# A change to a kernel

A Trainium2 kernel in raw Bass. Each change is traced through the code before it is run; then its result is given, and at the end why.

## The inputs

The reference program's inputs, by name, type and shape:

~~~text
x: float32 [8, 256, 256]
ctx_768: float32 [8, 120, 192]
L0_attn_in_proj_weight: float32 [768, 256]
L0_attn_in_proj_bias: float32 [768]
L0_attn_out_proj_weight: float32 [256, 256]
L0_attn_out_proj_bias: float32 [256]
L0_xattn_Wq: float32 [256, 256]
L0_xattn_bq: float32 [256]
L0_xattn_Wk: float32 [192, 256]
L0_xattn_bk: float32 [256]
L0_xattn_Wv: float32 [192, 256]
L0_xattn_bv: float32 [256]
L0_ffn_gate_w: float32 [256, 8]
L0_ffn_w1: float32 [8, 256, 1024]
L0_ffn_b1: float32 [8, 1024]
L0_ffn_w2: float32 [8, 1024, 256]
L0_ffn_b2: float32 [8, 256]
L1_attn_qw: float32 [256, 256]
L1_attn_kw: float32 [256, 256]
L1_attn_vw: float32 [256, 256]
L1_attn_ow: float32 [256, 256]
L1_xattn_w_q: float32 [256, 256]
L1_xattn_b_q: float32 [256]
L1_xattn_w_k: float32 [192, 256]
L1_xattn_b_k: float32 [256]
L1_xattn_w_v: float32 [192, 256]
L1_xattn_b_v: float32 [256]
L1_xattn_w_o: float32 [256, 256]
L1_xattn_b_o: float32 [256]
L1_ffn_gate_w: float32 [32, 256]
L1_ffn_w_gate_up: float32 [32, 256, 256]
L1_ffn_w_down: float32 [32, 128, 256]
L1_ffn_shared_w_gate_up: float32 [256, 256]
L1_ffn_shared_w_down: float32 [128, 256]
L2_attn_Wq: float32 [256, 256]
L2_attn_bq: float32 [256]
L2_attn_Wkd: float32 [256, 128]
L2_attn_bkd: float32 [128]
L2_attn_Wku: float32 [64, 512]
L2_attn_bku: float32 [512]
L2_attn_Wo: float32 [256, 256]
L2_attn_bo: float32 [256]
L2_xattn_W_d2v: float32 [256, 192]
L2_xattn_b_d2v: float32 [256]
L2_xattn_W_img: float32 [256, 256]
L2_xattn_b_img: float32 [256]
L2_xattn_W_txt: float32 [256, 256]
L2_xattn_b_txt: float32 [256]
L2_xattn_W_att0: float32 [128, 256]
L2_xattn_b_att0: float32 [128]
L2_xattn_W_att1: float32 [128, 256]
L2_xattn_b_att1: float32 [128]
L2_xattn_W_f1: float32 [1024, 512]
L2_xattn_b_f1: float32 [1024]
L2_xattn_W_f2: float32 [256, 1024]
L2_xattn_b_f2: float32 [256]
L2_ffn_Wq: float32 [512, 256]
L2_ffn_keys: float32 [4, 128, 2, 64]
L2_ffn_down_embed: float32 [4096, 256]
L2_ffn_up_embed: float32 [4096, 256]
L2_ffn_Wg: float32 [1024, 256]
L2_ffn_Wu: float32 [1024, 256]
L2_ffn_Wd: float32 [256, 1024]
L3_attn_in_proj_w: float32 [256, 512]
L3_attn_in_proj_b: float32 [512]
L3_attn_conv_w: float32 [256, 1, 3]
L3_attn_conv_b: float32 [256]
L3_attn_logit_a: float32 [256]
L3_attn_ssm_b: float32 [256]
L3_attn_ssm_c: float32 [256]
L3_attn_ssm_d: float32 [256]
L3_attn_out_proj_w: float32 [256, 256]
L3_attn_out_proj_b: float32 [256]
L3_attn_ln_w: float32 [256]
L3_attn_ln_b: float32 [256]
L3_xattn_Wq: float32 [256, 512]
L3_xattn_Wk: float32 [192, 512]
L3_xattn_Wv: float32 [192, 512]
L3_xattn_Wo: float32 [512, 256]
L3_xattn_bo: float32 [256]
L3_ffn_w1: float32 [256, 1024]
L3_ffn_b1: float32 [1024]
L3_ffn_w2: float32 [1024, 256]
L3_ffn_b2: float32 [256]
~~~

## The kernel

This version passes the check below. Parts that the changes do not touch are left out, as marked.

~~~python
import numpy as np
import concourse.bass as bass
from concourse import mybir
from contextlib import ExitStack
F32 = mybir.dt.float32
BF16 = mybir.dt.bfloat16
I32 = mybir.dt.int32
U32 = mybir.dt.uint32
ALU = mybir.AluOpType
ACT = mybir.ActivationFunctionType
AX = mybir.AxisListType
P = 128
B, SEQ, D = 8, 256, 256
T = B * SEQ
CTX, DC = 120, 192
DH = D // P
# ... lines 17 to 21 left out
        self.sem = handle
        self.base = 0
    def at(self, done, step=0, per=1):
        return self.base + step * per + done
class Chain:
    def __init__(self, eng, counts, step=0, per=0):
        self.eng, self.counts, self.step, self.per, self.n = eng, counts, step, per, 0
    def __call__(self, ins):
        self.n += 1
        ins.then_inc(self.counts.sem, 1)
        self.eng.wait_ge(self.counts.sem, self.counts.at(self.n, self.step, self.per))
def columns(*fields):
    at, out = 0, {}
# ... lines 35 to 39 left out
PACK = {
# ... lines 41 to 56 left out
    "L3x": columns(("wq", 2 * 512), ("wk", 2 * 512), ("wv", 2 * 512), ("wo", 4 * 256), ("bo", 2)),
}
CONST, CONST_N = columns(("ident", P), ("mean", P), ("cos", SEQ), ("sin", SEQ), ("eps", 1))
CONSTB, CONSTB_N = columns(("mask_same", P), ("mask_causal", P), ("mask_later", P), ("before", P), ("ones", P),
                           ("one", P))
HEADS16 = {
    "L0a": dict(kv="x", keys="same", mix=True),
    "L1a": dict(kv="x", keys="causal", rope=True),
    "L1x": dict(kv="c", keys="cross"),
    "L2a": dict(kv="lat", keys="causal"),
}
ATTENTION = {
    "L0x": dict(nkc=120, heads=1, hd=256, kv="c"),
# ... lines 70 to 78 stand in the diff
           "raised", "rounded", "floored", "shifts", "decay", "padded", "scanned", "gated", "summed", "bit_max",
           "bit_gmax", "bit_q", "bit_mm", "bit_lin", "fused", "fused_out", "qh_ready", "row_ready", "put",
           "x_even", "x_odd", "y_even", "y_odd", "y_done", "got_even", "got_odd", "got_head0", "got_head1",
           "got_head2", "got_head3", "zeroed", "filled", "ticked", "routed", "centred", "used", "dotted", *(f"tile{t}" for t in range(16)),
# ... lines 83 to 93 stand in the diff
CH = 512
NCH = T // CH
class Norm:
    def __init__(self, nc, c, name, y, ctx, out=None, fed=False):
        def sb(nm, shape):
            return ctx.enter_context(nc.sbuf_tensor(f"{name}_{nm}", shape, F32))
        self.fed = fed
        self.nc, self.c, self.y, self.out = nc, c, y, c.xT if out is None else out
        self.d2 = sb("d2", [P, 2, DH, CH])
        self.r, self.r2, self.t = sb("root", [P, 2, CH]), sb("square", [P, 2, CH]), sb("newton", [P, 2, CH])
    def cols(self, t, n):
        return t[:, :, n * CH:(n + 1) * CH]
# ... lines 106 to 108 left out
        s, nc, ps = self.c.sig, self.nc, self.c.psum
# ... lines 110 to 128 left out
    def act(self, act):
        s, nc, ps = self.c.sig, self.nc, self.c.psum
        nc.scalar.preload_act_table_set("natural_log_exp_and_others")
        for i in range(NCH + 1):
# ... lines 133 to 139 left out
            if n >= 0:
# ... lines 141 to 144 left out
                nc.scalar.activation(root, ps[:, self.banks(n)[1], :], ACT.Ln, bias=self.c.eps).then_inc(s["ln_ready"].sem, 1)
# ... lines 146 to 150 left out
        s, nc, ps = self.c.sig, self.nc, self.c.psum
        V = nc.vector
# ... lines 153 to 191 left out
def attention_stage(nc, c, name):
    a = ATTENTION[name]
    s = c.sig
    heads, hd, nkc, kv = a["heads"], a["hd"], a["nkc"], a["kv"]
    DV = heads * hd
    CT = DV // P
    wide = hd > P
    HB = 1 if wide else max(hd, 32)
    G = CT if wide else heads * HB // P
    PERG = 1 if wide else P // HB
    NH = 1 if wide else 2
    U = heads // NH
    mask = a.get("mask")
    causal = mask == "mask_causal"
    same = mask == "mask_same"
    mix = a.get("mix")
    rope = a.get("rope")
    ctx_keys = kv == "c"
    KTOK = CTX if ctx_keys else SEQ
    VT = 1 if ctx_keys else 2
    KN = CTX if ctx_keys else P
    KR = {"x": (P, P), "c": (P, DC - P), "lat": (64,)}[kv]
    KCH, KCHN = (B * CTX // 2, 2) if ctx_keys else (CH, NCH)
    w = c.w[name]
    bias = "bq" in w
    out_bias = "bo" in w
    out_proj = "wo" in w
    scale = float(hd) ** -0.5
    UP = 2 * U
    first = (0, P) if causal else (0, nkc)
    width = (P, nkc) if causal else (nkc, nkc)
    SC = first[1] + width[1]
    def tiles(qt):
        if same:
            return [(0, qt)]
        if causal:
            return [(kt * P, kt) for kt in range(qt + 1)]
        return [(0, 0)]
    def blocks():
        for i in range(NH):
            slot = 0
            for qt in range(2):
                for col, vt in tiles(qt):
                    yield i, qt, col, vt, slot
                    slot += 1
    NS = max(b[4] for b in blocks()) + 1
    def head_rows(u, i):
        h = u * 2 + i
        return h, h // PERG, slice(HB * (h % PERG), HB * (h % PERG) + HB)
    with ExitStack() as ctx:
        def sb(nm, shape, dt=F32, where=ctx):
            return where.enter_context(nc.sbuf_tensor(f"{name}_{nm}", shape, dt))
        Q = sb("Q", [P, G, T])
        K = sb("K", [P, G, B * KTOK])
        V = sb("V", [P, B * VT, DV])
        ps = c.psum
# ... lines 248 to 250 left out
        with ExitStack() as part:
            lat = sb("lat", [64, 1, T], F32, part) if kv == "lat" else None
            l2 = sb("l2", [64, 2, 2, CH], F32, part) if kv == "lat" else None
            R = sb("R", [P, G, CH], F32, part) if rope else None
# ... lines 255 to 258 left out
            with nc.Block() as block:
# ... lines 260 to 277 left out
                        e.then_inc(s["permuted"].sem, 1)
# ... lines 279 to 283 left out
                                pool.wait_ge(s["rope_mul"].sem, s["rope_mul"].at(r + 1, n, 2))
                                o = buf[:, :, bass.ds(n * CH, CH)]
                                nc.gpsimd.tensor_tensor(o, o, R[:, :, :], ALU.add).then_inc(s["rope_add"].sem, 1)
# ... lines 287 to 290 left out
                        pe.wait_ge(s["permuted"].sem, s["permuted"].at(1))
# ... lines 292 to 294 left out
                                pe.wait_ge(s["rope_mul"].sem, s["rope_mul"].at(r, n, 2))
# ... lines 296 to 298 left out
                                mm.then_inc(s["rope_proj"].sem, 1)
# ... lines 300 to 302 left out
                                pe.wait_ge(s["q_evac"].sem, s["q_evac"].at(g + 1 - G, n, G))
# ... lines 304 to 306 left out
                                pe.wait_ge(s["lat_ready"].sem, s["lat_ready"].at(0, n))
# ... lines 308 to 311 left out
                                mm.then_inc(s["lat_proj"].sem, 1)
                            pe.wait_ge(s["lat_ready"].sem, s["lat_ready"].at(NCH))
                        for n in range(KCHN):
                            for g in range(G):
                                pe.wait_ge(s["k_evac"].sem, s["k_evac"].at(g + 1 - G, n, G))
                                project("wk", ps[:, 4 + g, 0:KCH], ksrc, ktiles, g, n * KCH, KCH).then_inc(s["k_proj"].sem, 1)
                    if rope:
                        pe.wait_ge(s["rope_mul"].sem, s["rope_mul"].at(2 * NCH))
                    else:
                        pe.wait_ge(s["q_evac"].sem, s["q_evac"].at(G * NCH))
# ... lines 322 to 324 left out
                            pe.wait_ge(s["v_evac"].sem, s["v_evac"].at(t - 3))
# ... lines 326 to 328 left out
                        mm.then_inc(s["v_proj"].sem, 1)
                @block.scalar
                def _(act):
                    c.wait_weights(act, name)
                    if not rope:
                        with act.Fori(0, NCH) as n:
                            for g in range(G):
                                act.wait_ge(s["q_proj"].sem, s["q_proj"].at(g + 1, n, G))
                                nc.scalar.activation(Q[:, g, bass.ds(n * CH, CH)], ps[:, g, :], ACT.Identity,
                                                     bias=w["bq"][:, g:g + 1] if bias else 0.0).then_inc(s["q_evac"].sem, 1)
                    if kv == "lat":
                        with act.Fori(0, NCH // 2) as n:
                            for h in range(2):
                                act.wait_ge(s["lat_proj"].sem, s["lat_proj"].at(h + 1, n, 2))
                                for k in range(2):
                                    e = nc.scalar.activation(l2[:, h, k, :], ps[0:64, 4 + k, :], ACT.Gelu,
                                                             bias=w["bkd"][0:64, k:k + 1])
                                e.then_inc(s["lat_gelu"].sem, 1)
                @block.vector
                def _(dve):
                    c.wait_weights(dve, name)
                    if rope:
                        with dve.Fori(0, NCH) as n:
                            for r, buf in enumerate((Q, K)):
                                dve.wait_ge(s["rope_proj"].sem, s["rope_proj"].at(r + 1, n, 2))
                                dve.wait_ge(s["rope_add"].sem, s["rope_add"].at(r, n, 2))
# ... lines 355 to 362 left out
                                e.then_inc(s["rope_mul"].sem, 1)
                    else:
                        if kv == "lat":
                            with dve.Fori(0, NCH // 2) as n:
                                for h in range(2):
                                    dve.wait_ge(s["lat_gelu"].sem, s["lat_gelu"].at(h + 1, n, 2))
                                    nc.vector.tensor_tensor(lat[:, 0, bass.ds((2 * n + h) * CH, CH)], l2[:, h, 0, :], l2[:, h, 1, :],
                                                            ALU.add).then_inc(s["lat_ready"].sem, 1)
                        with dve.Fori(0, KCHN) as n:
                            for g in range(G):
                                dve.wait_ge(s["k_proj"].sem, s["k_proj"].at(g + 1, n, G))
# ... lines 374 to 378 left out
                                e.then_inc(s["k_evac"].sem, 1)
                    for t in range(B * VT):
                        dve.wait_ge(s["v_proj"].sem, s["v_proj"].at(t + 1))
                        if "bv" in w:
                            e = nc.vector.tensor_tensor(V[0:KN, t, :], ps[0:KN, t % 4, 0:DV], w["bv"][0:KN, :], ALU.add)
                        else:
                            e = nc.vector.tensor_copy(V[0:KN, t, :], ps[0:KN, t % 4, 0:DV])
                        e.then_inc(s["v_evac"].sem, 1)
            counts = dict(v_proj=B * VT, v_evac=B * VT, permuted=1 if mix else 0)
            if rope:
                counts.update(rope_proj=2 * NCH, rope_mul=2 * NCH, rope_add=2 * NCH)
            else:
                counts.update(q_proj=G * NCH, q_evac=G * NCH, k_proj=G * KCHN, k_evac=G * KCHN)
            if kv == "lat":
                counts.update(lat_proj=NCH, lat_gelu=NCH, lat_ready=NCH)
# ... lines 394 to 577 stand in the diff
            with nc.Block() as block:
                @block.tensor
                def _(pe):
                    def produce(n):
                        if n >= 2:
                            pe.wait_ge(s["y_ready"].sem, s["y_ready"].at(n - 1))
                        for o in range(DH):
                            for t in range(CT):
                                mm = nc.tensor.matmul(ps[:, 4 + 2 * (n % 2) + o, :], w["wo"][:, t * D + o * P:t * D + o * P + P],
                                                      AT[:, t, n * CH:(n + 1) * CH], start=(t == 0), stop=(t == CT - 1))
                        mm.then_inc(s["out_ready"].sem, 1)
                    norm.pe(pe, produce if out_proj else None)
# ... lines 590 to 593 left out
                def _(dve):
                    link = Chain(dve, s["dve_chain"])
                    def produce(n):
                        cols = slice(n * CH, (n + 1) * CH)
                        if out_proj:
                            dve.wait_ge(s["out_ready"].sem, s["out_ready"].at(n + 1))
# ... lines 600 to 615 left out
def heads_stage(nc, c, name):
    a = HEADS16[name]
    s, w, ps = c.sig, c.w[name], c.psum
    kv, keys, mix, rope = a["kv"], a["keys"], a.get("mix"), a.get("rope")
    ctx_keys = kv == "c"
    KTOK = CTX if ctx_keys else SEQ
    VT = 1 if ctx_keys else 2
    KN = CTX if ctx_keys else P
    KR = {"x": (P, P), "c": (P, DC - P), "lat": (64,)}[kv]
    KCH, KCHN = (B * CTX // 2, 2) if ctx_keys else (CH, NCH)
    bias, out_bias = "bq" in w, "bo" in w
    scale = float(HD) ** -0.5
    NT = T // P
    with ExitStack() as ctx:
        def sb(nm, shape, dt=F32, where=ctx):
            return where.enter_context(nc.sbuf_tensor(f"{name}_{nm}", shape, dt))
        Q = sb("Q", [P, G4, T])
        K = sb("K", [P, G4, B * KTOK])
        V = sb("V", [P, B * VT, HEADS * HP])
        AT = Q
# ... lines 636 to 641 left out
        with ExitStack() as part:
            lat = sb("lat", [64, 1, T], F32, part) if kv == "lat" else None
            l2 = sb("l2", [64, 2, 2, CH], F32, part) if kv == "lat" else None
            R = sb("R", [P, 2, DH, CH], F32, part) if rope else None
            Qc = sb("Qc", [P, DH, T], F32, part)
            Kc = sb("Kc", [P, DH, B * KTOK], F32, part)
# ... lines 648 to 650 left out
            items = [("q", n, CH) for n in range(NCH)], [("k", n, KCH) for n in range(KCHN)]
            if rope:
                items = [x for pair in zip(*items) for x in pair]
            else:
                items = items[0] + items[1]
# ... lines 656 to 658 left out
                    sp.wait_ge(s["rope_add"].sem, s["rope_add"].at(2 * n + (1 if kind == "q" else 2)))
# ... lines 660 to 667 left out
                    sp.wait_ge(s["q_clear"].sem, s["q_clear"].at(n // 2 + 1))
                else:
                    sp.wait_ge(s["k_clear"].sem, s["k_clear"].at(1))
# ... lines 671 to 673 left out
            with nc.Block() as block:
# ... lines 675 to 683 left out
                    sp.wait_ge(s["laid_q"].sem, s["laid_q"].at(64 * NCH))
                    sp.wait_ge(s["laid_k"].sem, s["laid_k"].at(64 * KCHN))
# ... lines 686 to 698 left out
                        e.then_inc(s["permuted"].sem, 1)
                    for n in range(2):
                        nc.gpsimd.memset(Q[:, :, n * T // 2:(n + 1) * T // 2], 0.0).then_inc(s["q_clear"].sem, 1)
                    pads = V[:, :, :].rearrange("p t (h d) -> p t h d", d=HP)
                    nc.gpsimd.memset(pads[:, :, :, HD:HD + 1], 1.0)
                    nc.gpsimd.memset(pads[:, :, :, HD + 1:HP], 0.0).then_inc(s["padded_v"].sem, 1)
# ... lines 705 to 707 left out
                                pool.wait_ge(s["rope_mul"].sem, s["rope_mul"].at(r + 1, n, 2))
                                nc.gpsimd.tensor_tensor(buf[:, :, n * CH:(n + 1) * CH], buf[:, :, n * CH:(n + 1) * CH], R[:, r, :, :], ALU.add)\
                                    .then_inc(s["rope_add"].sem, 1)
# ... lines 711 to 714 left out
                        pe.wait_ge(s["permuted"].sem, s["permuted"].at(1))
# ... lines 716 to 719 left out
                                    pe.wait_ge(s["rope_mul"].sem, s["rope_mul"].at(2 * n + r - 1))
# ... lines 721 to 723 left out
                                mm.then_inc(s["rope_proj"].sem, 1)
# ... lines 725 to 729 left out
                                    pe.wait_ge(s["q_evac"].sem, s["q_evac"].at(i - 3))
# ... lines 731 to 733 left out
                                pe.wait_ge(s["lat_ready"].sem, s["lat_ready"].at(0, n))
# ... lines 735 to 738 left out
                                mm.then_inc(s["lat_proj"].sem, 1)
                            pe.wait_ge(s["lat_ready"].sem, s["lat_ready"].at(NCH))
# ... lines 741 to 744 left out
                                    pe.wait_ge(s["k_evac"].sem, s["k_evac"].at(i - 3))
                                project("wk", ps[:, 4 + i % 4, 0:KCH], ksrc, ktiles, g, n * KCH, KCH).then_inc(s["k_proj"].sem, 1)
                    if rope:
                        pe.wait_ge(s["rope_mul"].sem, s["rope_mul"].at(2 * NCH - 1))
                    else:
                        pe.wait_ge(s["q_evac"].sem, s["q_evac"].at(DH * NCH))
# ... lines 751 to 753 left out
                            pe.wait_ge(s["v_evac"].sem, s["v_evac"].at(t - 3))
# ... lines 755 to 757 left out
                        mm.then_inc(s["v_proj"].sem, 1)
                @block.scalar
                def _(act):
                    c.wait_weights(act, name)
                    if not rope:
                        for n in range(NCH):
                            for g in range(DH):
                                i = DH * n + g
                                act.wait_ge(s["q_proj"].sem, s["q_proj"].at(i + 1))
                                nc.scalar.activation(Qc[:, g, n * CH:(n + 1) * CH], ps[:, i % 4, :], ACT.Identity,
                                                     bias=w["bq"][:, g:g + 1] if bias else 0.0).then_inc(s["q_evac"].sem, 1)
                    def latent():
                        for n in range(NCH):
                            act.wait_ge(s["lat_proj"].sem, s["lat_proj"].at(n + 1))
                            for k in range(2):
                                e = nc.scalar.activation(l2[:, n % 2, k, :], ps[0:64, 4 + k, :], ACT.Gelu,
                                                         bias=w["bkd"][0:64, k:k + 1])
                            e.then_inc(s["lat_gelu"].sem, 1)
# ... lines 776 to 780 left out
                    nc.vector.memset(K[:, :, :], -1.0).then_inc(s["k_clear"].sem, 1)
# ... lines 782 to 786 left out
                                dve.wait_ge(s["rope_proj"].sem, s["rope_proj"].at(r + 1, n, 2))
                                if n:
                                    dve.wait_ge(s["rope_add"].sem, s["rope_add"].at(2 * n + r - 1))
                                nc.vector.tensor_tensor(halves(buf[:, :, n * CH:(n + 1) * CH]), halves(ps[:, 4 * r:4 * r + DH, :]), cos, ALU.mult)
                                nc.vector.tensor_tensor(halves(R[:, r, :, :]), halves(ps[:, 4 * r + DH:4 * r + 2 * DH, :]), sin, ALU.mult)\
                                    .then_inc(s["rope_mul"].sem, 1)
# ... lines 793 to 795 left out
                                dve.wait_ge(s["lat_gelu"].sem, s["lat_gelu"].at(n + 1))
                                nc.vector.tensor_tensor(lat[:, 0, n * CH:(n + 1) * CH], l2[:, n % 2, 0, :], l2[:, n % 2, 1, :],
                                                        ALU.add).then_inc(s["lat_ready"].sem, 1)
# ... lines 799 to 801 left out
                                dve.wait_ge(s["k_proj"].sem, s["k_proj"].at(i + 1))
                                nc.vector.tensor_scalar(Kc[:, g, n * KCH:(n + 1) * KCH], ps[:, 4 + i % 4, 0:KCH], w["bk"][:, g:g + 1], None,
                                                        ALU.add).then_inc(s["k_evac"].sem, 1)
                    dve.wait_ge(s["padded_v"].sem, s["padded_v"].at(1))
                    for t in range(B * VT):
                        dve.wait_ge(s["v_proj"].sem, s["v_proj"].at(t + 1))
# ... lines 808 to 813 left out
                        e.then_inc(s["v_evac"].sem, 1)
# ... lines 815 to 834 left out
        NU = len(units)
# ... lines 836 to 861 left out
            MC = sb("MC", [P, 2, 4, HEADS * HP], F32, part)
# ... lines 863 to 890 left out
                            mm.then_inc(s["sc_done"].sem, 1)
                        else:
                            pe.wait_ge(s["mx_done"].sem, s["mx_done"].at((k + 1) * per_chunk))
# ... lines 894 to 897 left out
                            mm.then_inc(s["mt_done"].sem, 1)
                @block.vector
                def _(dve):
                    nc.vector.memset(MC[:, :, :, :], 0.0).then_inc(s["dve_chain"].sem, 1)
# ... lines 902 to 950 left out
                    def scores(u):
                        x, g = units[u]
                        if u:
                            pe.wait_ge(s["ex_done"].sem, s["ex_done"].at(u))
                        if mask_t:
                            mask_banks(0, mask_t)
                        for k0, kn, q0, qn, col in key_pairs(x):
                            for h in range(4):
                                mm = nc.tensor.matmul(ps[0:kn, h, col:col + qn], K[rows_of[h], g, k0:k0 + kn],
                                                      Q[rows_of[h], g, q0:q0 + qn], start=not mask_t, stop=True,
                                                      skip_group_check=True)
                        mm.then_inc(s["st_done"].sem, 1)
                    def values(u):
                        x, g = units[u]
                        pe.wait_ge(s["ex_done"].sem, s["ex_done"].at(u + 1))
                        if u >= 2:
                            pe.wait_ge(s["av_free"].sem, s["av_free"].at(u - 1))
                        for n, (k0, kn, q0, qn, col) in enumerate(key_pairs(x)):
                            vt = k0 // KN
                            o0 = n * P if keys == "causal" else col
                            for h in range(4):
                                hh = 4 * g + h
                                mm = nc.tensor.matmul(ps[rows_of[h], 4 + u % 2, o0:o0 + qn], V[0:kn, vt, hh * HP:(hh + 1) * HP],
                                                      PT[0:kn, u % 2, h, col:col + qn],
                                                      start=(n == 0 or keys != "causal"), stop=(n == 1 or keys != "causal"),
                                                      skip_group_check=True)
                        mm.then_inc(s["av_done"].sem, 1)
# ... lines 978 to 1054 left out
def moe_top1_stage(nc, c, ins):
    name = "L0f"
    s, w, ps = c.sig, c.w[name], c.psum
    E, F = 8, 1024
    FT = F // P
# ... lines 1060 to 1062 left out
    TILES = T // TILE + E - 1
# ... lines 1064 to 1066 left out
        def sb(nm, shape, dt=F32, where=ctx):
            return where.enter_context(nc.sbuf_tensor(f"{name}_{nm}", shape, dt))
# ... lines 1069 to 1208 left out
            def loop(eng, tile):
                with eng.Fori(0, TILES // 2) as n:
                    for k in range(2):
                        tile(n, k, False)
                tile(TILES // 2, 0, True)
# ... lines 1214 to 1245 left out
                    def turn(n, k):
                        pe.wait_ge(s[x_in[k % 2]].sem, s[x_in[k % 2]].at(16 * (k // 2 + 1), n, 16))
                        for q in range(TQ):
                            for j in range(DH):
                                mm = nc.tensor.transpose(ps[:, 4, j * TILE + q * P:j * TILE + q * P + P],
                                                         xe[:, k % 2, q, j * P:(j + 1) * P], c.ident)
                        mm.then_inc(s["turned"].sem, 1)
# ... lines 1253 to 1347 left out
def fixed_ffn_stage(nc, c, ins):
# ... lines 1349 to 1351 left out
    FT = F // P
    with ExitStack() as ctx:
        def sb(nm, shape, dt=F32):
            return ctx.enter_context(nc.sbuf_tensor(f"{name}_{nm}", shape, dt))
# ... lines 1356 to 1360 left out
        VL = 5
# ... lines 1362 to 1452 left out
def ssm_stage(nc, c, ins):
    name = "L3a"
    s, w, ps = c.sig, c.w[name], c.psum
    with ExitStack() as ctx:
        Y = ctx.enter_context(nc.sbuf_tensor(f"{name}_Y", [P, DH, T], F32))
        work = ctx.enter_context(ExitStack())
        def sb(nm, shape, dt=F32):
            return work.enter_context(nc.sbuf_tensor(f"{name}_{nm}", shape, dt))
# ... lines 1461 to 1467 left out
        VL = SCAN + 1
        def loop(eng, body):
            with eng.Fori(0, B // 2 - 1) as n:
                for h in range(2):
                    body(2 * n + h, h, True)
            for h in range(2):
                body(B - 2 + h, h, h == 0)
# ... lines 1475 to 1486 left out
                def body(b, h, more):
                    if more:
                        pe.wait_ge(s["q_evac"].sem, s["q_evac"].at(2, b, 2))
                        pe.wait_ge(s["k_evac"].sem, s["k_evac"].at(2, b, 2))
                        project_in(b + 1)
                    pe.wait_ge(s["normed"].sem, s["normed"].at(2, b, 2))
                    for o in range(DH):
                        for j in range(DH):
                            mm = nc.tensor.matmul(ps[:, 4 + h, o * SEQ:(o + 1) * SEQ], w["out"][:, j * D + o * P:j * D + o * P + P],
                                                  G[:, h, j, :], start=(j == 0), stop=(j == DH - 1))
                    mm.then_inc(s["out_ready"].sem, 1)
# ... lines 1498 to 1511 left out
                def body(b, h, more):
                    if more:
                        act.wait_ge(s["normed"].sem, s["normed"].at(0, b, 2))
                        evacuate(b + 1, 1 - h)
                    for k in range(2):
                        act.wait_ge(s["scanned"].sem, s["scanned"].at(k + 1, b, 2))
                        nc.scalar.activation(Z[:, h, k, :], Z[:, h, k, :], ACT.Silu).then_inc(s["gated"].sem, 1)
# ... lines 1519 to 1540 left out
                def body(b, h, more):
                    link = Chain(dve, s["dve_chain"], b, VL)
                    if more:
                        scan(b + 1, 1 - h, link)
                    for k in range(2):
                        dve.wait_ge(s["gated"].sem, s["gated"].at(k + 1, b, 2))
                        dve.wait_ge(s["k_evac"].sem, s["k_evac"].at(k + 1, b, 2))
                        nc.vector.tensor_tensor(G[:, h, k, :], U[:, h, k, :], Z[:, h, k, :], ALU.mult).then_inc(s["normed"].sem, 1)
                    dve.wait_ge(s["out_ready"].sem, s["out_ready"].at(1, b))
                    for k in range(2):
                        e = nc.vector.scalar_tensor_tensor(Y[:, k, bass.ds(b * SEQ, SEQ)], ps[:, 4 + h, k * SEQ:(k + 1) * SEQ],
                                                           w["bout"][:, k:k + 1], c.xT[:, k, bass.ds(b * SEQ, SEQ)], ALU.add, ALU.add)
                    link(e)
                    assert link.n == 1 + (SCAN if more else 0), link.n
# ... lines 1555 to 1592 left out
def bitnet_stage(nc, c, ins):
# ... lines 1594 to 1599 left out
    FT = F // P
    order = list(BITNET)
    with ExitStack() as ctx:
        def sb(nm, shape, dt=F32, where=ctx):
            return where.enter_context(nc.sbuf_tensor(f"{name}_{nm}", shape, dt))
# ... lines 1605 to 1753 left out
        with ExitStack() as part:
# ... lines 1755 to 1761 left out
            def turn(k, n, a, h):
                return s[k].at(2 * a + h + 1, n, 4)
            with nc.Block() as block:
# ... lines 1765 to 1811 left out
                def _(dve):
                    VL = 8
# ... lines 1814 to 1939 left out
        def sb(nm, shape, dt=F32, where=ctx):
            return where.enter_context(nc.sbuf_tensor(f"{name}_{nm}", shape, dt))
# ... lines 1942 to 2128 left out
                    def turn(e):
                        pe.wait_ge(s[x_in[e % NB]].sem, s[x_in[e % NB]].at(32 * (e // NB + 1)))
                        if e >= 2:
                            pe.wait_ge(s["evac_a"].sem, s["evac_a"].at(e - 1))
                        for q in range(2):
                            for j in range(DH):
                                mm = nc.tensor.transpose(ps[:, e % 2, j * CAP + q * P:j * CAP + q * P + P],
                                                         xe[:, e % NB, q, j * P:(j + 1) * P], c.ident)
                        mm.then_inc(s["turned"].sem, 1)
# ... lines 2138 to 2264 left out
        def sb(nm, shape, dt=F32):
            return work.enter_context(nc.sbuf_tensor(f"{name}_{nm}", shape, dt))
# ... lines 2267 to 2411 left out
                def exps(t):
                    act.wait_ge(s["pk_cent"].sem, s["pk_cent"].at(t + 1))
                    nc.scalar.activation(sc[:, :, :], sc[:, :, :], ACT.Exp).then_inc(s["pk_prob"].sem, 1)
# ... lines 2415 to 2763 left out
~~~

## The check

Each version is built for the chip and then run in the instruction-level simulator with its race detector on. The run must end, and the outputs must be finite and agree with the reference within bounds. A version can fail by a data race, a semaphore race, a deadlock, NaN or inf, wrong values, a read of memory that it has not written, or a refusal by the build. The simulator fills memory that was never written with NaN and refuses most reads of bytes that still belong to an earlier tile.

## Change 1, to the kernel above

~~~diff
--- before.py
+++ after.py
@@ -70,9 +70,9 @@
     "L3x": dict(nkc=120, heads=8, hd=64, kv="c"),
 }
 STAGES = ["L0a", "L0x", "L0f", "L1a", "L1x", "L1f", "L2a", "L2x", "L2f", "L3a", "L3x", "L3f"]
-SIGNALS = ["xs_ready", "q_proj", "q_evac", "k_proj", "k_evac", "lat_proj", "lat_ready", "lat_gelu", "masked",
-           "maxed", "inverted", "permuted", "rope_proj", "rope_mul", "rope_add", "v_proj", "v_evac", "scores",
-           "negmax", "probs", "turned", "evac_a", "evac_b", "mixed", "normed", "at_ready", "at_evac", "out_ready",
+SIGNALS = ["xs_ready", "q_proj", "q_evac", "k_proj", "k_evac", "lat_proj", "lat_ready", "lat_gelu",
+           "permuted", "rope_proj", "rope_mul", "rope_add", "v_proj", "v_evac", "scores",
+           "negmax", "probs", "turned", "evac_a", "evac_b", "mixed", "normed", "at_ready", "out_ready",
            "y_ready", "mean_ready", "d_ready", "sq_ready", "var_ready", "x_ready", "veps_ready", "ln_ready",
            "root_ready", "exp_ready", "newton", "dve_chain", "loaded", "pack_even_landed", "pack_odd_landed", "route_pe", "route_dve",
            "route_act", "even_landed", "hidden_pe", "hidden", "down_pe", "acc_done", "down_free", "ends", "rise",
@@ -83,11 +83,11 @@
            *(f"expert{k}" for k in range(4)),
            "pk_q", "pk_qe", "pk_sim", "pk_sime", "pk_cent", "pk_prob", "pk_routed", "pk_up", "pk_silu", "pk_hid", "pk_part",
            "pk_down", "pk_dots", "pk_gate", "pk_mix", "pk_diag", "pk_used", "pk_ycopy", "pk_yturn", "pk_yadd", "pk_dadd",
-           "padded_v", "q_clear", "k_clear", "laid_q", "laid_k", "put0", "put1", *(f"laid_a{n}" for n in range(4)), "sc_done", "mx_done", "mt_done", "mt_added", "st_done", "ex_done", "av_done", "av_free",
+           "padded_v", "q_clear", "k_clear", "laid_q", "laid_k", "put0", "put1", *(f"laid_a{n}" for n in range(4)), "sc_done", "mx_done", "mt_done", "mt_added", "mt_copied", "dn_copied", "st_done", "ex_done", "av_done", "av_free",
            "at_done"]
 FREE_AT_START = dict(x_ready=1, acc_done=1, down_free=1, fused_out=2, y_even=1, y_odd=1, ticked=1, routed=1,
                      used=4, normed=1, q_evac=4, k_evac=4, lat_ready=1, rope_mul=1, rope_add=1, scores=9, turned=2, mixed=2,
-                     at_evac=1, evac_a=1, evac_b=1, hidden=8, down_pe=2, y_done=2)
+                     evac_a=1, evac_b=1, hidden=8, down_pe=2, y_done=2)
 FILLS = 17
 class Core:
     pass
@@ -394,184 +394,157 @@
             for k, n in counts.items():
                 s[k].base += n
         AT = sb("AT", [P, CT, T])
+        if wide:
+            units = [[(0, 2 * u, [(slice(0, P), 0), (slice(0, P), 1)]), (2, 2 * u + 1, [(slice(0, P), 0), (slice(0, P), 1)])]
+                     for u in range(B // 2)]
+        else:
+            units = [[(2 * i + j, b, [(slice(hd * i, hd * (i + 1)), 2 * half + j)]) for j in range(2) for i in range(2)]
+                     for b in range(B) for half in range(2)]
+        NU = len(units)
+        PB = 1 if wide else 2
         with ExitStack() as part:
-            Qc = sb("Qc", [P, 2, G, SEQ], F32, part)
-            Kc = sb("Kc", [P, 2, G, KTOK], F32, part)
-            Pr = sb("Pr", [P, 2, NH, SC], F32, part)
-            PT = sb("PT", [P, 2, NH, NS, P], F32, part)
-            mx = sb("mx", [P, 2, NH, 2], F32, part)
-            nm = sb("nm", [P, 2, NH, 2], F32, part)
-            rs = sb("rs", [P, 2, 2, heads], F32, part)
-            rr = sb("rr", [P, 2, 2, heads], F32, part)
-            A = sb("A", [P, 2, DV], F32, part)
-            def pair_units():
-                return [(h, u, h * U + u) for h in range(2) for u in range(U)]
-            def later(n, v, by):
-                v += by
-                m, v = n + v // UP, v % UP
-                if isinstance(n, int) and m >= B // 2:
-                    return None
-                return m, v // U, v % U, v
-            def loop(eng, body):
-                with eng.Fori(0, B // 2 - 1) as n:
-                    body(n)
-                body(B // 2 - 1)
+            MC = sb("MC", [P, 2, 2, P], F32, part)
+            MT = sb("MT", [P, 2, SEQ], F32, part)
+            PT = sb("PT", [P, 2, 2, PB * SEQ], F32, part)
+            DN = sb("DN", [P, 2, 2 * SEQ], F32, part)
+            ones = sb("ones", [P, P], F32, part)
+            def key_cols(b):
+                return slice(b * CTX, (b + 1) * CTX)
             with nc.Block() as block:
                 @block.gpsimd
                 def _(pool):
-                    with pool.Fori(0, B // 2) as n:
-                        for h in range(2):
-                            b = 2 * n + h
-                            pool.wait_ge(s["scores"].sem, s["scores"].at((h - 1) * U, n, UP))
-                            nc.gpsimd.tensor_copy(Qc[:, h, :, :], Q[:, :, bass.ds(b * SEQ, SEQ)])
-                            last = nc.gpsimd.tensor_copy(Kc[:, h, :, :], K[:, :, bass.ds(b * KTOK, KTOK)])
-                            last.then_inc(s["xs_ready"].sem, 1)
+                    nc.gpsimd.memset(ones[:, :], 1.0).then_inc(s["mt_copied"].sem, 1)
                 @block.tensor
                 def _(pe):
-                    def scores(m, h, u, v):
-                        if u == 0:
-                            pe.wait_ge(s["xs_ready"].sem, s["xs_ready"].at(h + 1, m, 2))
-                        for i in range(NH):
-                            bank = 2 * (v % 2) + i
-                            for qt in range(2):
-                                k0, k1 = (qt * P, qt * P + P) if same else (0, (qt + 1) * P) if causal else (0, CTX)
-                                for g in range(G) if wide else (head_rows(u, i)[1],):
-                                    rows = slice(0, P) if wide else head_rows(u, i)[2]
-                                    mm = nc.tensor.matmul(ps[:, bank, first[qt]:first[qt] + k1 - k0],
-                                                          Qc[rows, h, g, qt * P:qt * P + P], Kc[rows, h, g, k0:k1],
-                                                          start=not wide or g == 0,
-                                                          stop=not wide or g == G - 1, skip_group_check=True)
-                        mm.then_inc(s["scores"].sem, 1)
-                    def turn(n, h, u, v):
-                        pe.wait_ge(s["probs"].sem, s["probs"].at(v + 1, n, UP))
-                        pe.wait_ge(s["evac_a"].sem, s["evac_a"].at(v, n, UP))
-                        if NH > 1:
-                            pe.wait_ge(s["evac_b"].sem, s["evac_b"].at(v, n, UP))
-                        for i, qt, col, vt, slot in blocks():
-                            mm = nc.tensor.transpose(ps[0:KN, 4 + i, slot * P:slot * P + P],
-                                                     Pr[:, v % 2, i, first[qt] + col:first[qt] + col + KN], c.ident[:, :])
-                        mm.then_inc(s["turned"].sem, 1)
-                    def mix_values(n, h, u, v):
-                        if u == 0:
-                            pe.wait_ge(s["at_evac"].sem, s["at_evac"].at(h, n, 2))
-                        pe.wait_ge(s["evac_a"].sem, s["evac_a"].at(v + 1, n, UP))
-                        if NH > 1:
-                            pe.wait_ge(s["evac_b"].sem, s["evac_b"].at(v + 1, n, UP))
-                        for i, qt, col, vt, slot in blocks():
-                            hh = 0 if wide else 2 * u + i
-                            tl = tiles(qt)
-                            mm = nc.tensor.matmul(ps[:, 6 + qt, hh * hd:(hh + 1) * hd], PT[0:KN, v % 2, i, slot, :],
-                                                  V[0:KN, bass.ds((2 * n + h) * VT + vt, 1), hh * hd:(hh + 1) * hd]
-                                                  .rearrange("p a d -> p (a d)"),
-                                                  start=(vt == tl[0][1]), stop=(vt == tl[-1][1]))
-                        mm.then_inc(s["mixed"].sem, 1)
-                    def outputs(n, h):
-                        pe.wait_ge(s["normed"].sem, s["normed"].at(2 * h + 2, n, 4))
+                    def scores(u):
+                        if u:
+                            pe.wait_ge(s["mx_done"].sem, s["mx_done"].at(u))
                         for qt in range(2):
-                            for t in range(CT):
-                                mm = nc.tensor.transpose(ps[:, 6 + t // 2, (t % 2) * SEQ + qt * P:(t % 2) * SEQ + qt * P + P],
-                                                         A[:, qt, t * P:(t + 1) * P], c.ident[:, :])
-                        mm.then_inc(s["at_ready"].sem, 1)
-                    def body(n):
-                        for h, u, v in pair_units():
-                            turn(n, h, u, v)
-                            nxt = later(n, v, 2)
-                            if nxt:
-                                scores(*nxt)
-                            mix_values(n, h, u, v)
-                            if u == U - 1:
-                                outputs(n, h)
-                    scores(0, 0, 0, 0)
-                    scores(0, 1 // U, 1 % U, 1)
-                    loop(pe, body)
+                            for r, b, parts in units[u]:
+                                q0 = b * SEQ + qt * P
+                                col = (r % 2 * 2 + qt) * CTX
+                                for k, (rows, g) in enumerate(parts):
+                                    mm = nc.tensor.matmul(ps[:, r // 2, col:col + CTX], Q[rows, g, q0:q0 + P], K[rows, g, key_cols(b)],
+                                                          start=(k == 0), stop=(k == len(parts) - 1), skip_group_check=True)
+                        mm.then_inc(s["sc_done"].sem, 1)
+                    def maxima(u):
+                        pe.wait_ge(s["mx_done"].sem, s["mx_done"].at(u + 1))
+                        if u:
+                            pe.wait_ge(s["mt_copied"].sem, s["mt_copied"].at(u + 1))
+                        for qt in range(2):
+                            mm = nc.tensor.transpose(ps[:, 7, qt * P:(qt + 1) * P], MC[:, u % 2, qt, :], c.ident)
+                        mm.then_inc(s["mt_done"].sem, 1)
+                    def turned_scores(u):
+                        if u:
+                            pe.wait_ge(s["ex_done"].sem, s["ex_done"].at(u))
+                        pe.wait_ge(s["mt_copied"].sem, s["mt_copied"].at(u + 2))
+                        for j in range(PB):
+                            heads_j = [x for x in units[u] if x[0] % 2 == j]
+                            for k in range(len(heads_j[0][2])):
+                                for r, b, parts in heads_j:
+                                    rows, g = parts[k]
+                                    nc.tensor.matmul(ps[0:CTX, 2 + r // 2, j * SEQ:(j + 1) * SEQ], K[rows, g, key_cols(b)],
+                                                     Q[rows, g, b * SEQ:(b + 1) * SEQ], start=(k == 0), stop=False, skip_group_check=True)
+                            for r, b, parts in heads_j:
+                                mm = nc.tensor.matmul(ps[0:CTX, 2 + r // 2, j * SEQ:(j + 1) * SEQ], ones[32 * r:32 * r + 32, 0:CTX],
+                                                      MT[32 * r:32 * r + 32, u % 2, :], start=False, stop=True, skip_group_check=True)
+                        mm.then_inc(s["st_done"].sem, 1)
+                    def values(u):
+                        pe.wait_ge(s["ex_done"].sem, s["ex_done"].at(u + 1))
+                        if u:
+                            pe.wait_ge(s["at_done"].sem, s["at_done"].at(u))
+                        for r, b, parts in units[u]:
+                            i, j = r // 2, r % 2
+                            probs = PT[0:CTX, u % 2, i, j * SEQ:(j + 1) * SEQ]
+                            if wide:
+                                for o in range(DH):
+                                    nc.tensor.matmul(ps[:, 4 + o, i * SEQ:(i + 1) * SEQ], V[0:CTX, b, o * P:(o + 1) * P], probs,
+                                                     start=True, stop=True, skip_group_check=True)
+                            else:
+                                h = 2 * parts[0][1] + i
+                                nc.tensor.matmul(ps[hd * i:hd * (i + 1), 4, j * SEQ:(j + 1) * SEQ], V[0:CTX, b, h * hd:(h + 1) * hd],
+                                                 probs, start=True, stop=True, skip_group_check=True)
+                        for r, b, parts in units[u]:
+                            i, j = r // 2, r % 2
+                            probs = PT[0:CTX, u % 2, i, j * SEQ:(j + 1) * SEQ]
+                            if wide:
+                                mm = nc.tensor.matmul(ps[:, 6, i * SEQ:(i + 1) * SEQ], ones[0:CTX, :], probs,
+                                                      start=True, stop=True, skip_group_check=True)
+                            else:
+                                mm = nc.tensor.matmul(ps[hd * i:hd * (i + 1), 6, j * SEQ:(j + 1) * SEQ], ones[0:CTX, 0:hd],
+                                                      probs, start=True, stop=True, skip_group_check=True)
+                        mm.then_inc(s["av_done"].sem, 1)
+                    pe.wait_ge(s["mt_copied"].sem, s["mt_copied"].at(1))
+                    scores(0)
+                    maxima(0)
+                    scores(1)
+                    for u in range(NU):
+                        turned_scores(u)
+                        if u + 1 < NU:
+                            maxima(u + 1)
+                        if u + 2 < NU:
+                            scores(u + 2)
+                        if u:
+                            values(u - 1)
+                    values(NU - 1)
                 @block.scalar
                 def _(act):
-                    def exps(m, h, u, v):
-                        act.wait_ge(s["negmax"].sem, s["negmax"].at(v + 1, m, UP))
-                        act.wait_ge(s["turned"].sem, s["turned"].at(v - 1, m, UP))
-                        for i in range(NH):
-                            for qt in range(2):
-                                at = slice(first[qt], first[qt] + width[qt])
-                                hh = 0 if wide else 2 * u + i
-                                e = nc.scalar.activation(Pr[:, v % 2, i, at], ps[:, 2 * (v % 2) + i, at], ACT.Exp,
-                                                         bias=nm[:, v % 2, i, qt:qt + 1], scale=scale,
-                                                         accum_out=rs[:, h, qt, hh:hh + 1])
-                        e.then_inc(s["probs"].sem, 1)
-                    def body(n):
-                        for h, u, v in pair_units():
-                            nxt = later(n, v, 1)
-                            if nxt:
-                                exps(*nxt)
-                            if NH > 1:
-                                act.wait_ge(s["turned"].sem, s["turned"].at(v + 1, n, UP))
-                                act.wait_ge(s["mixed"].sem, s["mixed"].at(v - 1, n, UP))
-                                nc.scalar.copy(PT[0:KN, v % 2, 1, :, :], ps[0:KN, 5, 0:NS * P]
-                                               .rearrange("p (n q) -> p n q", q=P)).then_inc(s["evac_b"].sem, 1)
-                            if u == U - 1:
-                                b = 2 * n + h
-                                act.wait_ge(s["at_ready"].sem, s["at_ready"].at(h + 1, n, 2))
-                                at = ps[:, 6:6 + CT // 2, :].rearrange("p n (t q) -> p (n t) q", q=SEQ)
-                                if mix:
-                                    for t in range(CT):
-                                        for qt in range(2):
-                                            e = nc.scalar.copy(
-                                                AT[:, t, :].rearrange("p (s q) -> p s q", s=B)[:, :, bass.ds(b * 32 + qt * 16, 16)],
-                                                at[:, t, qt * P:(qt + 1) * P].rearrange("p (s q) -> p s q", s=B))
-                                else:
-                                    e = nc.scalar.copy(AT[:, :, bass.ds(b * SEQ, SEQ)], at)
-                                e.then_inc(s["at_evac"].sem, 1)
-                    exps(0, 0, 0, 0)
-                    loop(act, body)
+                    def copy_maxima(u):
+                        act.wait_ge(s["mt_done"].sem, s["mt_done"].at(u + 1))
+                        if u >= 2:
+                            act.wait_ge(s["st_done"].sem, s["st_done"].at(u - 1))
+                        nc.scalar.activation(MT[:, u % 2, :], ps[:, 7, 0:SEQ], ACT.Copy, scale=-1.0).then_inc(s["mt_copied"].sem, 1)
+                    def copy_sums(u):
+                        act.wait_ge(s["av_done"].sem, s["av_done"].at(u + 1))
+                        if u >= 2:
+                            act.wait_ge(s["at_done"].sem, s["at_done"].at(u - 1))
+                        nc.scalar.copy(DN[:, u % 2, :], ps[:, 6, :]).then_inc(s["dn_copied"].sem, 1)
+                    act.wait_ge(s["mt_copied"].sem, s["mt_copied"].at(1))
+                    copy_maxima(0)
+                    for u in range(NU):
+                        act.wait_ge(s["st_done"].sem, s["st_done"].at(u + 1))
+                        if u >= 2:
+                            act.wait_ge(s["av_done"].sem, s["av_done"].at(u - 1))
+                        nc.scalar.activation(PT[0:CTX, u % 2, :, :], ps[0:CTX, 2:4, 0:PB * SEQ], ACT.Exp, scale=scale)\
+                            .then_inc(s["ex_done"].sem, 1)
+                        if u + 1 < NU:
+                            copy_maxima(u + 1)
+                        if u:
+                            copy_sums(u - 1)
+                    copy_sums(NU - 1)
                 @block.vector
                 def _(dve):
-                    def negmax(m, h, u, v):
-                        dve.wait_ge(s["scores"].sem, s["scores"].at(v + 1, m, UP))
-                        k = 2 * (v % 2)
-                        if mask:
-                            own = ps[:, k:k + NH, 0:2 * nkc].rearrange("p h (q n) -> p h q n", n=nkc)[:, :, :, 0:P]
-                            nc.vector.tensor_tensor(own, own, c.masks[mask].unsqueeze(1).unsqueeze(1).broadcast_to([P, NH, 2, P]),
-                                                    ALU.add).then_inc(s["masked"].sem, 1)
-                            dve.wait_ge(s["masked"].sem, s["masked"].at(v + 1, m, UP))
-                        if causal:
-                            for qt in range(2):
-                                e = nc.vector.tensor_reduce(mx[:, v % 2, :, qt], ps[:, k:k + NH, first[qt]:first[qt] + width[qt]],
-                                                            AX.X, ALU.max)
+                    link = Chain(dve, s["dve_chain"])
+                    link(nc.vector.memset(MC[:, :, :, :], 0.0))
+                    def largest(u):
+                        dve.wait_ge(s["sc_done"].sem, s["sc_done"].at(u + 1))
+                        if u >= 2:
+                            dve.wait_ge(s["mt_done"].sem, s["mt_done"].at(u - 1))
+                        own = MC[:, u % 2, :, :].rearrange("p q (i j d) -> p i j q d", i=2, d=32)[:, :, 0:PB, :, 0]
+                        nc.vector.tensor_reduce(own, ps[:, 0:2, 0:PB * 2 * CTX].rearrange("p i (j q n) -> p i j q n", j=PB, n=CTX),
+                                                AX.X, ALU.max).then_inc(s["mx_done"].sem, 1)
+                    def divide(u):
+                        dve.wait_ge(s["dn_copied"].sem, s["dn_copied"].at(u + 1))
+                        r, b, parts = units[u][0]
+                        if wide:
+                            out = AT[:, :, b * SEQ:(b + 2) * SEQ]
+                            total = DN[:, u % 2, :].unsqueeze(1).broadcast_to([P, DH, 2 * SEQ])
+                            nc.vector.tensor_tensor(out, ps[:, 4:6, :], total, ALU.mult).then_inc(s["at_done"].sem, 1)
                         else:
-                            e = nc.vector.tensor_reduce(mx[:, v % 2, :, :], ps[:, k:k + NH, 0:SC]
-                                                        .rearrange("p h (q n) -> p h q n", n=nkc), AX.X, ALU.max)
-                        e.then_inc(s["maxed"].sem, 1)
-                        dve.wait_ge(s["maxed"].sem, s["maxed"].at(v + 1, m, UP))
-                        nc.vector.tensor_scalar(nm[:, v % 2, :, :], mx[:, v % 2, :, :], -scale, None, ALU.mult)\
-                            .then_inc(s["negmax"].sem, 1)
-                    def body(n):
-                        for h, u, v in pair_units():
-                            dve.wait_ge(s["turned"].sem, s["turned"].at(v + 1, n, UP))
-                            dve.wait_ge(s["mixed"].sem, s["mixed"].at(v - 1, n, UP))
-                            nc.vector.tensor_copy(PT[0:KN, v % 2, 0, :, :], ps[0:KN, 4, 0:NS * P]
-                                                  .rearrange("p (n q) -> p n q", q=P)).then_inc(s["evac_a"].sem, 1)
-                            nxt = later(n, v, 2)
-                            if nxt:
-                                negmax(*nxt)
-                            if u == U - 1:
-                                dve.wait_ge(s["mixed"].sem, s["mixed"].at(v + 1, n, UP))
-                                nc.vector.reciprocal(rr[:, h, :, :], rs[:, h, :, :]).then_inc(s["inverted"].sem, 1)
-                                dve.wait_ge(s["inverted"].sem, s["inverted"].at(h + 1, n, 2))
-                                for qt in range(2):
-                                    nc.vector.tensor_tensor(A[:, qt, :].rearrange("p (h d) -> p h d", d=hd),
-                                                            ps[:, 6 + qt, 0:DV].rearrange("p (h d) -> p h d", d=hd),
-                                                            rr[:, h, qt, :].unsqueeze(2).broadcast_to([P, heads, hd]),
-                                                            ALU.mult).then_inc(s["normed"].sem, 1)
-                    negmax(0, 0, 0, 0)
-                    negmax(0, 1 // U, 1 % U, 1)
-                    loop(dve, body)
-            counts = dict(xs_ready=B, scores=B * U, maxed=B * U, negmax=B * U, probs=B * U, turned=B * U, evac_a=B * U,
-                          mixed=B * U, normed=2 * B, at_ready=B, at_evac=B, inverted=B)
-            if NH > 1:
-                counts["evac_b"] = B * U
-            if mask:
-                counts["masked"] = B * U
-            for k, n in counts.items():
-                s[k].base += n
+                            g = parts[0][1]
+                            out = AT[:, g:g + 2, b * SEQ:(b + 1) * SEQ]
+                            nc.vector.tensor_tensor(out, ps[:, 4, :].rearrange("p (g q) -> p g q", g=2),
+                                                    DN[:, u % 2, :].rearrange("p (g q) -> p g q", g=2), ALU.mult).then_inc(s["at_done"].sem, 1)
+                    for u in range(NU + 1):
+                        if u < NU:
+                            largest(u)
+                        if u >= 2:
+                            divide(u - 2)
+                    divide(NU - 1)
+                    s["dve_chain"].base += link.n
+            for k in ("sc_done", "mx_done", "mt_done", "st_done", "ex_done", "av_done", "dn_copied", "at_done"):
+                s[k].base += NU
+            s["mt_copied"].base += NU + 1
         with ExitStack() as part:
             y = Q[:, 0:DH, :]
             norm = Norm(nc, c, name + "_norm", y, part, fed=True) if G >= DH else None
~~~

### Trace

1. Hunks, in order.
 - SIGNALS loses `masked`, `maxed`, `inverted` and `at_evac`.
 - SIGNALS gains `mt_copied` and `dn_copied`; FREE_AT_START loses `at_evac=1`.
 - The attention block drops Qc, Kc, Pr, mx, nm, rs, rr and A.
 - It gains MC, MT, PT, DN and `ones`, plus a `units` list: NU=4 when wide (L0x), 16 for L3x.
 - GpSimd: now one memset of `ones`.
 - TensorE: scores go to banks 0-1, turned maxima to 7, turned scores to 2-3, values to 4-5, sums to 6.
 - ScalarE: `copy_maxima`, Exp into PT, `copy_sums` into DN.
 - VectorE: `largest` into MC, `divide` into AT.
 - Bases: eight signals grow by NU, `mt_copied` by NU+1, `dve_chain` by `link.n`.

2. Names. No printed line outside the removed block uses the four dropped signals. The left-out lines cannot be checked. Both printed ATTENTION entries have `kv="c"` and neither has mask, mix or rope, so dropping the mask add and the mixed AT copy loses nothing for them.

3. Can different increments meet a wait on `mt_copied`? GpSimd's memset gives 1. ScalarE runs `act.wait_ge(... mt_copied.at(1))` before `copy_maxima(0)`, so its increments 2, 3, ... follow. TensorE waits for 1 before anything else, which also covers its reads of `ones`. Ordered.

4. Banks 0-1. `scores(u)` waits `mx_done.at(u)`, so it overwrites only after `largest(u-1)` has read. The highest column is (1*2+1)*120+120 = 480, within 512. When wide, each accumulating pair k=0, k=1 is finished before the next start in that bank, so clearing the bits harms no open group. For hd=64, row halves i=0 and i=1 write banks 0 and 1 separately.

5. MC. The memset is closed by `link(...)`. `largest(0)` writes columns 32*(2i+j) of each qt slab; 2*2*32 = 128 matches P. With PB=1 these are columns 0 and 64, i.e. r=0 and 2. Reuse at u=2 waits `mt_done.at(1)`, when transposes of unit 0 are complete. The reduce has one PSUM input with free dims (2, PB, 2, 120) and an SBUF output, both expressible.

6. Bank 7 and MT. `maxima(1)` waits `mt_copied.at(2)`, meaning `copy_maxima(0)` is done. `copy_maxima(2)` overwrites MT slot 0 after `st_done.at(1)`. Row 32r of MT holds the negated maximum, and the other rows of each 32-row group are zero.

7. Banks 2-3. `turned_scores(u)` waits `ex_done.at(u)` and `mt_copied.at(u+2)`. It accumulates K.T@Q and then `ones[32r:32r+32].T @ MT[...]`, which adds -max to every key row for each query. For L3x, do different row tiles meet in one bank? In bank 2 the sequence is rows 0-63, 0-31, 0-63, 32-63: neighbours always share rows. In bank 3 it is 64-127, 64-95, 64-127, 96-127, likewise. The PSUM page of the Trainium skill warns of two row tiles in one bank; here neighbours into one bank are never disjoint tiles. When wide, rows 0-127 precede rows 0-31 in bank 2, and 64-95 in bank 3.

8. PT. Exp for u=2 waits `av_done.at(1)`, so `values(0)` has finished with slot 0. It writes partitions 0-119, and all readers take `0:CTX`. The argument is scale*(s - max), at most about 0, so no overflow.

9. Banks 4-6. `values(u)` waits `at_done.at(u)`. Does that protect bank 6 from `copy_sums(u-1)`? `divide(u-1)` itself waited `dn_copied.at(u)`, so the chain covers the ScalarE read. Head mapping: g = 2*half+j, h = 2g+i, and output `AT[:, g:g+2]` takes the j halves of bank 4. For wide, banks 4:6 are [o, i*SEQ+q], matching `AT[:, :, b*SEQ:(b+2)*SEQ]` with b=2u. Addresses agree. During `divide` VectorE reads 4-5 while ScalarE may read only 6, 7 or 2-3: no shared bank.

10. DN slots. `copy_sums(2)` waits `at_done.at(1)`, after `divide(0)` read slot 0.

11. Progress. First trips: PE scores 0, maxima 0, scores 1, turned 0, maxima 1, scores 2; turned 1 (needs ex_done 1, mt_copied 3), maxima 2 (mx_done 3), scores 3, values 0. VectorE runs largest 0, 1, 2 before divide 0, so mx_done 3 arrives. ScalarE reaches `copy_sums(0)` after exp 1 and copy_maxima 2, both fed by then. Middle trip u=2: maxima 3 needs largest 3, behind divide 0, behind values 0, already issued. Last: the VectorE loop at u=NU does divide NU-2, then `divide(NU-1)`; `copy_sums(NU-1)` waits av_done NU, given by the last `values`. Counts are NU each, and `mt_copied` is 1+NU, matching the bases. `link.n` is 1. No cycle.

12. Space. The new buffers take 2+2+(4 or 8)+4+0.5 KiB per partition, at most 16.5 KiB. The removed Qc alone was 2*G*256*4 bytes, 8 KiB at G=4, and Kc, Pr, PT and A add well beyond the rest. No growth.

13. Arithmetic of normalisation. The sums matmul `ones[0:CTX, :]` with `probs` leaves S = sum of exp in bank 6. `nc.scalar.copy(DN[:, u % 2, :], ps[:, 6, :])` stores S itself: a plain copy, no reciprocal. Does anything invert it later? `divide` is `nc.vector.tensor_tensor(out, ps[:, 4:6, :], total, ALU.mult)` for wide, and the hd=64 branch is also `ALU.mult`. The removed code had `nc.vector.reciprocal(rr..., rs...)` before its multiply; no line replaces it. So AT = (sum p*v)*S, where attention needs (sum p*v)/S.

14. Size. S lies between 1 and 120, so AT is off by S squared, differing per query and head. With S=50 the factor is 2500. In L3x AT passes through `wo`, where heads with different S are mixed. The normalisation in both stages acts on a sum; if that sum includes the residual, as a transformer's would, scale does not cancel (those lines are left out). Per-head factors in L3x would not cancel even without a residual. Values stay finite: exp is at most about 1 and the factor is bounded by 14400.

15. Weighing. Waits, banks, slots and operands hold on the printed lines. The missing inversion is certain on every schedule, and it gives finite, wrong numbers from L0x on. The forecast is wrong values.

Verdict before the run: it gives wrong values (chance of passing: 3 in 100).

### Result

The version failed with a data race.

~~~text
PsumBankConflict: PSUM bank conflict (core 0): PE WRITE(psum) and the earlier PE WRITE(psum) both use PSUM bank 2, partitions 0-31, and nothing orders them: the earlier instruction is PE instruction #7183 and engine PE is only synchronized with PE instructions through #7172. PSUM collision: two Tensor Engine matmuls from different row tiles (stationary operands at SBUF partitions 0 and 32, tiling mode 32x128) write the same PSUM bank quadrant (partitions 0-119 and 0-119) without ordering. The PE array runs different row tiles of one tiling mode concurrently; on trn2 this is NRT error 1004 (PSUM_COLLISION) at 4 or more fp32 columns per matmul and silently wrong sums at 1-2 columns.
Prior Instruction I-20643 :  PE Matmult out=[dt.float32@psum_set+1024:[[4096, 120], [1, 256]]] in=[dt.float32@L3x_MT_set:[[512, 32], [1, 256]], dt.float32@L3x_ones_set:[[128, 32], [1, 120]]] start_tensor_calc=False stop_tensor_calc=True tile_size=(32, 128) tile_position=(0, 0) 
Current Instruction I-20647 :  PE Matmult out=[dt.float32@psum_set+1280:[[4096, 120], [1, 256]]] in=[dt.float32@L3x_MT_set+16384:[[512, 32], [1, 256]], dt.float32@L3x_ones_set+4096:[[128, 32], [1, 120]]] start_tensor_calc=False stop_tensor_calc=True tile_size=(32, 128) tile_position=(32, 0) 
~~~

## Trying a fix

The message names two L3x matmuls into PSUM bank 2: the earlier, #7183, reads `ones` and MT at partition 0, the current one at partition 32, both in mode 32x128. In `turned_scores`, r=0 and r=1 share bank `2 + r // 2`, and the added `ones[32 * r:32 * r + 32, 0:CTX]` gives them different row tiles. The K-Q matmul between them, over rows 0-63, is no wait; PE is synchronized only through #7172. Step 7 took shared rows for order. Bank 3 repeats it with rows 64 and 96. A completion wait between the j=0 and j=1 maxima orders both pairs; across units `ex_done` already does. Separately, step 13's missing inversion holds: a chained reciprocal of DN before both multiplies supplies it.

~~~diff
--- before.py
+++ after.py
@@ -72,5 +72,5 @@
 STAGES = ["L0a", "L0x", "L0f", "L1a", "L1x", "L1f", "L2a", "L2x", "L2f", "L3a", "L3x", "L3f"]
 SIGNALS = ["xs_ready", "q_proj", "q_evac", "k_proj", "k_evac", "lat_proj", "lat_ready", "lat_gelu",
-           "permuted", "rope_proj", "rope_mul", "rope_add", "v_proj", "v_evac", "scores",
+           "permuted", "rope_proj", "rope_mul", "rope_add", "v_proj", "v_evac", "scores", "row_done",
            "negmax", "probs", "turned", "evac_a", "evac_b", "mixed", "normed", "at_ready", "out_ready",
            "y_ready", "mean_ready", "d_ready", "sq_ready", "var_ready", "x_ready", "veps_ready", "ln_ready",
@@ -446,7 +446,11 @@
                                     nc.tensor.matmul(ps[0:CTX, 2 + r // 2, j * SEQ:(j + 1) * SEQ], K[rows, g, key_cols(b)],
                                                      Q[rows, g, b * SEQ:(b + 1) * SEQ], start=(k == 0), stop=False, skip_group_check=True)
+                            if j:
+                                pe.wait_ge(s["row_done"].sem, s["row_done"].at(u + 1))
                             for r, b, parts in heads_j:
                                 mm = nc.tensor.matmul(ps[0:CTX, 2 + r // 2, j * SEQ:(j + 1) * SEQ], ones[32 * r:32 * r + 32, 0:CTX],
                                                       MT[32 * r:32 * r + 32, u % 2, :], start=False, stop=True, skip_group_check=True)
+                            if j + 1 < PB:
+                                mm.then_inc(s["row_done"].sem, 1)
                         mm.then_inc(s["st_done"].sem, 1)
                     def values(u):
@@ -526,4 +530,5 @@
                     def divide(u):
                         dve.wait_ge(s["dn_copied"].sem, s["dn_copied"].at(u + 1))
+                        link(nc.vector.reciprocal(DN[:, u % 2, :], DN[:, u % 2, :]))
                         r, b, parts = units[u][0]
                         if wide:
@@ -546,4 +551,5 @@
                 s[k].base += NU
             s["mt_copied"].base += NU + 1
+            s["row_done"].base += NU * (PB - 1)
         with ExitStack() as part:
             y = Q[:, 0:DH, :]
~~~

The j=0 bank 3 matmul, last of its pair, raises `row_done`; PE waits for it before either j=1 maximum matmul, so both row-tile pairs are ordered. The count is one per L3x unit and none when wide, matching the base. The reciprocal is linked before its reader, and `link.n` carries its count; `at_done` still guards DN reuse. The new signal fits, since four were removed and two added. A left-out use of the signal list or a numerical bound remains the risk. Chance of passing: 85 in 100.

The patched version passed the check.

The run confirms the two edits together: the race is gone and the outputs agree; the patched version was not run on a chip. `row_done` adds real order, so it cures the collision, in bank 3 as in bank 2. The one wait also orders each j=0 maximum before the j=1 maximum of the other bank, which the rule does not ask for; the K·Q matmuls stay ahead of the wait. No run tested the reciprocal alone, and none showed the wrong values it removes.

## Why change 1 failed

The deciding rule is in the message and on the PSUM page of the Trainium skill: two Tensor Engine writes from different row tiles of one tiling mode must not meet unordered in one bank quadrant, and software has to synchronise them. Before the change, `head_rows` gave head i the rows from 64·i and `scores` gave it bank `2 * (v % 2) + i`, so in L3x each score bank had one row tile.

The one matmul between the pair that writes bank 2 reads operand rows 0-63; no rule shown says that it orders them, and no run here settles whether a chip would be harmed.

The trace in hindsight. Step 7 went wrong. It said "neighbours always share rows", which is so, and assumed, citing no rule, that a 64-row matmul between two 32-row matmuls orders them. All pairs with no wait between them for the earlier one's completion had to be compared.

Step 13's finding is true of the failing version, and the patched version removes it with a reciprocal of DN before the multiply. The race stopped the run first, so the outputs were never compared. Step 15's "Waits, banks, slots and operands hold" was false, and its forecast rested on it: a wrong value shows only when outputs are compared, while a race stops the simulator on the way.

Step 12's "No growth" is also false for L0x, though it is not the fault: with G=2 the removed buffers took 12096 bytes per partition and the new ones take 12800; only L3x shrinks.

To carry over. When matmuls with 32- or 64-row operands are added, list for each PSUM bank quadrant every row tile that writes it, and compare all pairs of one tiling mode that no wait for the earlier write's completion orders, not only neighbours. An overlapping matmul between two of them is no order unless a rule says so.
